# A change to a kernel

A Trainium2 kernel in raw Bass. Each change is traced through the code before it is run; then its result is given, and at the end why.

## The inputs

From the reference program:

~~~python
kernel_name = 'mk_flamingo_gated_d1_seqx_r8_256cd6'
~~~

The reference program's inputs, by name, type and shape:

~~~text
x: float32 [8, 256, 128]
ctx_512: float32 [8, 256, 64]
g_xattn: float32 [1]
g_ffn: float32 [1]
L0_xattn_Wk: float32 [128, 128]
L0_xattn_bk: float32 [128]
L0_xattn_Wq: float32 [128, 128]
L0_xattn_bq: float32 [128]
L0_xattn_Wv: float32 [128, 128]
L0_xattn_bv: float32 [128]
L0_xattn_Wck: float32 [64, 128]
L0_xattn_bck: float32 [128]
L0_xattn_Wcq: float32 [128, 128]
L0_xattn_bcq: float32 [128]
L0_xattn_Wcv: float32 [64, 128]
L0_xattn_bcv: float32 [128]
L0_xattn_Wp: float32 [128, 128]
L0_xattn_bp: float32 [128]
L0_ffn_w1: float32 [8, 512, 128]
L0_ffn_w2: float32 [8, 128, 256]
L0_ffn_router_w: float32 [8, 128]
~~~

## The kernel

This version passes the check below. Parts that the changes do not touch are left out, as marked.

~~~python
from contextlib import ExitStack
import concourse.bass as bass
from concourse import mybir
F32 = mybir.dt.float32
F32R = mybir.dt.float32r
BF16 = mybir.dt.bfloat16
ALU = mybir.AluOpType
ACT = mybir.ActivationFunctionType
AX_X = mybir.AxisListType.X
P = 128
NB, T, C = 8, 256, 128
CC = 64
H, D = 16, 8
QT = T // P
NTILE = NB * QT
STEPS = 8
GH = 4
QUAD = P // GH
SCALE = float(D) ** -0.5
MASKED = -1e30
BF16_ONES = 0x3F803F80
EPS = 1e-5
NP = 3
PART_ROWS = NP * D
ROWS = 96
MROWS = ROWS + 3
Q, K, QC, KC = range(4)
NE, INTER, TOPK = 8, 256, 2
CHUNK = 512
NTOK = NB * T
NCHUNK = NTOK // CHUNK
CT = CHUNK // P
IT = INTER // P
WCOLS = 2 * INTER + IT * C
def gated_attention_experts(nc, x, ctx_in, gates, wqk, wck, bqk, wv, wcv, wp, bvp, w12t, rwt, ones_in, scratch, out):
    with ExitStack() as es, ExitStack() as stacks:
        def kept(name, shape, dt=F32):
            return es.enter_context(nc.sbuf_tensor(name, shape, dt))
        def sb(name, shape, dt=F32):
            return es.enter_context(nc.sbuf_tensor(name, shape, dt))
        def stack_sb(name, shape, dt):
            return stacks.enter_context(nc.sbuf_tensor(name, shape, dt))
        def sem(name):
            return es.enter_context(nc.semaphore(name))
        x_all = kept("x_all", [P, NTILE, C])
        tgate = kept("tgate", [P, 2])
        ident = kept("ident", [P, P])
        identb = kept("identb", [P, P], BF16)
        minus_half = kept("minus_half", [P, CT])
        w_hi = kept("w_hi", [P, NE, WCOLS], F32R)
        w_lo = kept("w_lo", [P, NE, WCOLS], F32R)
        rw_sb = kept("rw_sb", [P, NE])
        w_stage = sb("w_stage", [P, WCOLS])
        wqk_sb = sb("wqk_sb", [P, 3, C])
        wck_sb = sb("wck_sb", [CC, C])
        bqk_sb = sb("bqk_sb", [P, 4])
        wv_sb = sb("wv_sb", [P, C])
        wcv_sb = sb("wcv_sb", [CC, C])
        wp_sb = sb("wp_sb", [P, C])
        bvp_sb = sb("bvp_sb", [P, 3, C])
        gate_sb = sb("gate_sb", [P, 2])
# ... lines 62 to 79 left out
        o_sb = sb("o_sb", [P, 2, 2 * T])
        rden = sb("rden", [P, 2, QT, GH])
        ynorm = sb("ynorm", [P, 2, QT, GH, D])
        y_sb = sb("y_sb", [P, QT, C])
        yT = sb("yT", [P, T])
        proj_b = sb("proj_b", [P, QT, C])
        qstack, kstack = [], []
        for par in range(2):
# ... lines 88 to 98 left out
        logit = sb("logit", [P, CT, NE])
        top = sb("top", [P, CT])
        total = sb("total", [P, CT])
        expo = sb("expo", [P, CT, NE])
        prob = sb("prob", [P, CT, NE])
        earlier = sb("earlier", [P, NE, NE])
# ... lines 105 to 115 left out
        y_hi = sb("y_hi", [P, 2, IT, CHUNK], F32R)
        y_lo = sb("y_lo", [P, 2, IT, CHUNK], F32R)
        out_t = sb("out_t", [P, CHUNK])
        psum = es.enter_context(nc.psum_tensor("psum", [P, 8, 512], F32))
# ... lines 120 to 122 left out
        bank_t = psum[:, 5, :]
# ... lines 124 to 129 left out
        bank_turn = psum[:, 6, :]
# ... lines 131 to 134 left out
        const_pool, const_dve = sem("const_pool"), sem("const_dve")
# ... lines 136 to 155 left out
        normed = sem("normed")
        y_turned, y_copied, projected = sem("y_turned"), sem("y_copied"), sem("projected")
        x1_step = sem("x1_step")
# ... lines 159 to 163 left out
        x_turned, x_rounded, x_copied, x_split = sem("x_turned"), sem("x_rounded"), sem("x_copied"), sem("x_split")
        routed, shifted_logits, expo_done, route_step = sem("routed"), sem("shifted_logits"), sem("expo_done"), sem("route_step")
        comb_step, comb_turned, comb_copied = sem("comb_step"), sem("comb_turned"), sem("comb_copied")
        comb_spread = sem("comb_spread")
        gate_ready, gate_read = sem("gate_ready"), sem("gate_read")
        up_ready, up_read = sem("up_ready"), sem("up_read")
        y_ready, y_rounded, y_split = sem("y_ready"), sem("y_rounded"), sem("y_split")
        gated_done = sem("gated_done")
        down_done = sem("down_done")
        out_ready, out_copied, out_turned, out_added, stored = (
            sem("out_ready"), sem("out_copied"), sem("out_turned"), sem("out_added"), sem("stored"))
        ROUTE = 12
        NORM = 2 * CT + 1 + CT
        def group(s):
            return s % 2, GH * (s // 2)
        LEAD, TURN = 3, 2
        FRONT_SLOTS = [(0, 3), (1, 0), (1, 2), (2, 0), (2, 2), (3, 0), (3, 2)]
        def front_bank(b, item):
            if isinstance(b, int) and b == 0:
                return [bank_f, bank_f, bank_o, bank_t, bank_a[0], bank_a[1], bank_b[0]][item]
            return bank_f
        def pe_turn_x(pe, pc):
            pe.wait_ge(norm_step, NORM * (pc + 1))
            if not isinstance(pc, int) or pc > 0:
                pe.wait_ge(out_added, pc)
                pe.wait_ge(comb_copied, pc)
            for t in range(CT):
                mm = nc.tensor.transpose(bank_turn[:, P * t:P * (t + 1)], xn2[:, t, :], ident[:, :])
            mm.then_inc(x_turned, 1)
        def pe_route(pe, pc):
            pe.wait_ge(x_copied, pc + 1)
            for t in range(CT):
                mm = nc.tensor.matmul(bank_turn[:, NE * t:NE * (t + 1)], x_t[:, P * t:P * (t + 1)], rw_sb[:, :],
                                      start=True, stop=True)
            mm.then_inc(routed, 1)
        def pe_turn_comb(pe, pc):
            pe.wait_ge(comb_step, 2 * pc + 2)
            pe.nop(nofuse=True)
            for t in range(CT):
                mm = nc.tensor.transpose(bank_turn.bitcast(BF16)[0:3 * NE, P * t:P * (t + 1)],
                                         combparts[:, t, :, :].rearrange("p c e -> p (c e)"), identb[:, :])
            mm.then_inc(comb_turned, 1)
        def pe_turn_sum(pe, c):
            pe.wait_ge(out_copied, c + 2)
            if not isinstance(c, int) or c < NCHUNK - 1:
                pe.wait_ge(comb_copied, c + 2)
            for t in range(CT):
                mm = nc.tensor.transpose(bank_turn[:, P * t:P * (t + 1)], out_t[:, P * t:P * (t + 1)], ident[:, :])
            mm.then_inc(out_turned, 1)
        def pe_down(pe, c, e, k):
            n = (c * NE + e) * IT + k
            pe.wait_ge(y_split, n + 5)
            if e == 0 and k == 0:
                pe.wait_ge(out_copied, c + 1)
            col = 2 * INTER + C * k
            for i, (w, yy) in enumerate(((w_hi, y_hi), (w_hi, y_lo), (w_lo, y_hi))):
                mm = nc.tensor.matmul(bank_out, w[:, e, col:col + C], yy[:, e % 2, k, :],
                                      start=e + k + i == 0, stop=e == NE - 1 and k == IT - 1 and i == 2)
            mm.then_inc(down_done, 1)
            if e == NE - 1 and k == IT - 1:
                pe.wait_ge(down_done, n + 5)
                pe.sem_inc(out_ready, 1)
        def pe_chunk(pe, c, first=False, last=False):
            tok = bass.ds(c * CHUNK, CHUNK)
            pe.wait_ge(x_split, c + 1)
            def up(e, k):
                n = (c * NE + e) * IT + k
                for bank, col, read, ready in ((bank_gate[k], P * k, gate_read, gate_ready),
                                               (bank_up[k], INTER + P * k, up_read, up_ready)):
                    if first and e == 0:
                        pe.wait_ge(maxed if read is gate_read else exped, NB * STEPS * GH)
                    pe.wait_ge(read, n + 1)
                    for i, (w, xx) in enumerate(((w_hi, x_hi), (w_hi, x_lo), (w_lo, x_hi))):
                        mm = nc.tensor.matmul(bank, w[:, e, col:col + P], xx[:, tok], start=i == 0, stop=i == 2)
                    mm.then_inc(ready, 1)
            for e in range(NE):
                for k in range(IT):
                    up(e, k)
                    if k == 0:
                        if first and e == 0:
                            pe.wait_ge(consts, 6)
                            pe.wait_ge(m_copied, NB * STEPS)
                        if first and e == 1:
                            pe.wait_ge(o_copied, NB * 4)
                        if e == 0:
                            pe.wait_ge(comb_copied, c + 1)
                        if not (first and e < 2):
                            pe.wait_ge(y_ready, (c * NE + e - 1) * IT)
                        pe.nop(nofuse=True)
                        nc.tensor.matmul(bank_comb[e % 2], pick[:, e, :], comb_t[:, tok], start=True, stop=True)\
                            .then_inc(comb_spread, 1)
                    if first and (e, k) == (0, 0):
                        pe_turn_out(pe, NB - 1, 3)
                    if first and (e, k) == (0, 1):
                        pe_turn_y(pe, NB - 1)
                    if first and (e, k) == (1, 0):
                        pe_project(pe, NB - 1)
                        pe.wait_ge(x1_step, 2 * NB)
                    if e > 0:
                        pe_down(pe, c, e - 1, k)
                    elif not first:
                        pe_down(pe, c - 1, NE - 1, k)
                    if (e, k) == (1, 1) and not first:
                        pe_turn_sum(pe, c - 1)
                    if not last:
                        if (e, k) == (2, 1):
                            pe_turn_x(pe, c + 1)
# ... lines 271 to 274 left out
        def dve_norm_chunk(dve, pc, piece):
            if piece == 0:
                for t in range(CT):
                    nc.vector.bn_stats(stats2[:, t, :], x_all[:, CT * pc + t, :]).then_inc(norm_step, 1)
            elif piece == 1:
                dve.wait_ge(norm_step, NORM * pc + CT)
                dve.nop(nofuse=True)
# ... lines 282 to 294 left out
        def dve_copy_x(dve, pc):
            dve.wait_ge(x_rounded, pc + 1)
            if not isinstance(pc, int) or pc > 0:
                dve.wait_ge(routed, pc)
                dve.wait_ge(x_split, pc)
            nc.vector.tensor_copy(x_t[:, :], bank_turn).then_inc(x_copied, 1)
        def dve_route(dve, pc, piece):
            step = ROUTE * pc
# ... lines 303 to 305 left out
            if piece == 0:
# ... lines 307 to 309 left out
                nc.vector.tensor_tensor(logit[:, :, :], r, top[:, :].unsqueeze(2).to_broadcast([P, CT, NE]),
                                        ALU.subtract).then_inc(shifted_logits, 1)
            elif piece == 1:
                dve.wait_ge(expo_done, pc + 1)
                nc.vector.tensor_reduce(top[:, :], expo[:, :, :], AX_X, ALU.add).then_inc(route_step, 1)
                dve.wait_ge(route_step, step + 2)
                nc.vector.reciprocal(total[:, :], top[:, :]).then_inc(route_step, 1)
# ... lines 317 to 353 left out
            else:
                dve.wait_ge(comb_turned, pc + 1)
                nc.vector.tensor_copy(comb_t[:, bass.ds(pc * CHUNK, CHUNK)],
                                      bank_turn.bitcast(BF16)[0:3 * NE, 0:CHUNK]).then_inc(comb_copied, 1)
        def dve_add_sum(dve, c):
            dve.wait_ge(out_turned, c + 2)
            for t in range(CT):
                op = nc.vector.scalar_tensor_tensor(out=x_all[:, CT * c + t, :],
                                                    in0=bank_turn[:, P * t:P * (t + 1)],
                                                    scalar=tgate[:, 1:2], in1=x_all[:, CT * c + t, :],
                                                    op0=ALU.mult, op1=ALU.add)
            op.then_inc(out_added, 1)
        PREPARE = {(0, 0): (dve_norm_chunk, 0), (0, 1): (dve_norm_chunk, 1), (1, 0): (dve_norm_chunk, 2), (1, 1): (dve_norm_chunk, 3),
                   (3, 0): (dve_copy_x,), (4, 0): (dve_route, 0), (5, 0): (dve_route, 1), (5, 1): (dve_route, 2),
                   (6, 0): (dve_route, 3), (6, 1): (dve_route, 4), (7, 0): (dve_route, 5)}
        def dve_chunk(dve, c, first=False, last=False):
            for e in range(NE):
                for k in range(IT):
                    n = (c * NE + e) * IT + k
                    if first and (e, k) == (1, 0):
                        dve_residual(dve, NB - 1)
                    dve.wait_ge(up_ready, n + 1)
                    dve.wait_ge(gate_read, n + 3)
# ... lines 377 to 379 left out
                    dve.wait_ge(comb_spread, c * NE + e + 1)
                    dve.wait_ge(y_split, n + 1)
                    nc.vector.tensor_tensor(y[:, e % 2, k, :], gated[:, k, :], bank_comb[e % 2], ALU.mult)\
                        .then_inc(y_ready, 1)
                    if (e, k) == (2, 0) and not first:
                        dve_add_sum(dve, c - 1)
                    if not last and (e, k) in PREPARE:
                        step, *piece = PREPARE[e, k]
                        step(dve, c + 1, *piece)
        def act_round_x(act, pc):
            act.wait_ge(x_turned, pc + 1)
            nc.scalar.copy(x_hi[:, bass.ds(pc * CHUNK, CHUNK)], bank_turn).then_inc(x_rounded, 1)
        def act_exp_logits(act, pc):
            act.wait_ge(shifted_logits, pc + 1)
            nc.scalar.activation(expo[:, :, :], logit[:, :, :], ACT.Exp).then_inc(expo_done, 1)
        def act_copy_sum(act, c):
            act.wait_ge(out_ready, c + 1)
            act.wait_ge(out_turned, c + 1)
            nc.scalar.copy(out_t[:, :], bank_out).then_inc(out_copied, 1)
        def act_chunk(act, c, first=False, last=False):
            def round_y(e, k):
                n = (c * NE + e) * IT + k
                act.wait_ge(y_ready, n + 1)
                act.wait_ge(down_done, n + 1)
                nc.scalar.copy(y_hi[:, e % 2, k, :], y[:, e % 2, k, :]).then_inc(y_rounded, 1)
            for e in range(NE):
                for k in range(IT):
# ... lines 407 to 410 left out
                    if first and (e, k) == (0, 1):
                        act_copy_y(act, NB - 1)
                    if k == 1:
                        round_y(e, 0)
                    elif e > 0:
                        round_y(e - 1, 1)
                    if (e, k) == (1, 0) and not first:
                        act_copy_sum(act, c - 1)
                    if not last and (e, k) == (3, 0):
                        act_round_x(act, c + 1)
                    if not last and (e, k) == (4, 0):
                        act_exp_logits(act, c + 1)
            round_y(NE - 1, 1)
        def pool_root_experts(pool, pc):
            pool.wait_ge(norm_step, NORM * pc + 2 * CT + 1)
            nc.gpsimd.tensor_tensor(rstd2[:, :], vareps2[:, :], minus_half[:, :], ALU.pow).then_inc(rooted2, 1)
        def pool_split_x(pool, pc):
            pool.wait_ge(x_rounded, pc + 1)
            pool.wait_ge(x_copied, pc + 1)
            nc.gpsimd.tensor_tensor(x_lo[:, bass.ds(pc * CHUNK, CHUNK)], x_t[:, :],
                                    x_hi[:, bass.ds(pc * CHUNK, CHUNK)].bitcast(F32), ALU.subtract)\
                .then_inc(x_split, 1)
        def pool_chunk(pool, c, first=False, last=False):
            for e in range(NE):
                for k in range(IT):
                    n = (c * NE + e) * IT + k
                    pool.wait_ge(y_rounded, n + 1)
                    pool.wait_ge(down_done, n + 1)
                    nc.gpsimd.tensor_tensor(y_lo[:, e % 2, k, :], y[:, e % 2, k, :],
                                            y_hi[:, e % 2, k, :].bitcast(F32), ALU.subtract).then_inc(y_split, 1)
                    if not last and (e, k) == (0, 1):
                        pool_root_experts(pool, c + 1)
                    if not last and (e, k) == (3, 1):
                        pool_split_x(pool, c + 1)
        def chunks(eng, run):
            run(eng, 0, first=True)
            with eng.Fori(1, NCHUNK - 1) as c:
                run(eng, c)
            run(eng, NCHUNK - 1, last=True)
        def pe_scores(pe, b, par, s):
            attn, h0 = group(s)
            for j in range(GH):
                if s == attn and j == 0:
                    pe.wait_ge(stacked[QC if attn else Q], 16 * NP * (b + 1))
                    pe.wait_ge(stacked[KC if attn else K], 16 * (b + 1))
                yield
                u = (b * STEPS + s) * GH + j
                if not (isinstance(u, int) and u < 2):
                    pe.wait_ge(maxed, u - 1)
                q = qstack[par][0:ROWS, attn, h0 + j, :]
                k = kstack[par][0:ROWS, attn, h0 + j, :]
                a = bank_a[j % 2]
                if attn == 0:
                    nc.tensor.matmul(a[:, 0:P], q[:, 0:P], k[:, 0:P], start=True, stop=False)
                    nc.tensor.matmul(a[:, 0:P], identb[:, :], mask_qk[:, :], start=False, stop=True)
                    nc.tensor.matmul(a[:, P:P + T], q[:, P:T], k[:, :], start=True, stop=True)
# ... lines 467 to 514 left out
        def pe_turn_max(pe, b, s):
            g = b * STEPS + s
            pe.wait_ge(msplit, 5 * (g + 1))
            if not (isinstance(g, int) and g == 0):
                pe.wait_ge(m_copied, g)
            for t in range(QT):
                mm = nc.tensor.transpose(bank_m[0:3 * GH, P * t:P * (t + 1)],
                                         mparts[:, s % 2, t, :, :].rearrange("p c h -> p (c h)"), identb[:, :])
            mm.then_inc(m_turned, 1)
        def pe_turn_out(pe, b, r):
            pair = b * 4 + r
            pe.wait_ge(o_copied, pair + 1)
            if r == 0 and not (isinstance(b, int) and b == 0):
                pe.wait_ge(x1_step, 2 * b)
            if r > 0:
                pe.wait_ge(normed, 3 * pair)
            for n in range(4):
                mm = nc.tensor.transpose(bank_t[:, P * n:P * (n + 1)], o_sb[:, r % 2, P * n:P * (n + 1)],
                                         ident[:, :])
            mm.then_inc(o_turned, 1)
        def pe_turn_y(pe, b):
            pe.wait_ge(normed, 3 * 4 * (b + 1))
            for t in range(QT):
                mm = nc.tensor.transpose(bank_t[:, P * t:P * (t + 1)], y_sb[:, t, :], ident[:, :])
            mm.then_inc(y_turned, 1)
        def pe_project(pe, b):
            pe.wait_ge(y_copied, b + 1)
            for t in range(QT):
                mm = nc.tensor.matmul(bank_t[:, P * t:P * (t + 1)], yT[:, P * t:P * (t + 1)], wp_sb[:, :],
                                      start=True, stop=True)
            mm.then_inc(projected, 1)
        def pe_front(pe, b, par, item):
            startup = isinstance(b, int) and b == 0
            bank = front_bank(b, item)
            if item == 0:
                if not startup:
                    pe.wait_ge(front_dve, 10 * b)
                pe.wait_ge(ln_step, 7 * (b + 1))
                for t in range(QT):
                    mm = nc.tensor.transpose(bank[:, P * t:P * (t + 1)], xn[:, t, :], ident[:, :])
            elif item <= 4:
                n = item - 1
                if n == 0:
                    pe.wait_ge(front_act, 5 * b + 1)
                elif not startup:
                    pe.wait_ge(front_dve, 10 * b + 2 * n - 1)
                if n == KC:
                    pe.wait_ge(ctx_loaded[par], 8 * (b - par) + 16)
                    pe.nop(nofuse=True)
                w, src = (wck_sb, ctxT[:, par, :]) if n == KC else (wqk_sb[:, n, :], xnT)
                mm = nc.tensor.matmul(bank[:, 0:T], w[:, :], src[:, :], start=True, stop=True)
            else:
                if not startup:
                    pe.wait_ge(front_dve, 10 * b + (7 if item == 5 else 9))
                src, w = (xnT, wv_sb) if item == 5 else (ctxT[:, par, :], wcv_sb)
                for t in range(QT):
                    mm = nc.tensor.matmul(bank[:, P * t:P * (t + 1)], src[:, P * t:P * (t + 1)], w[:, :],
                                          start=True, stop=True)
            mm.then_inc(front_filled, 1)
        def later(b, par, s, by):
            return (b, par, s + by) if s + by < STEPS else (b + 1, 1 - par, s + by - STEPS)
        def pe_batch(pe, b, par, first=False, last=False):
            for s in range(STEPS):
# ... lines 578 to 584 left out
                for j in range(GH):
# ... lines 586 to 605 left out
                    if last and (s, j) == (4, 1):
                        pe.wait_ge(front_dve, 10 * NB)
                        pe_turn_x(pe, 0)
                    if last and (s, j) == (5, 1):
# ... lines 610 to 612 left out
        def dve_statistics(dve, b):
            for t in range(QT):
                nc.vector.bn_stats(stats[:, t, :], x_all[:, QT * b + t, :]).then_inc(ln_step, 1)
            for t in range(QT):
                dve.wait_ge(ln_step, 7 * b + 1 + t)
                dve.nop(nofuse=True)
                nc.vector.bn_aggr(meanvar[:, t, :], stats[:, t, :]).then_inc(ln_step, 1)
            dve.wait_ge(ln_step, 7 * b + 4)
            nc.vector.tensor_scalar(vareps[:, :], meanvar[:, :, 1], EPS, None, ALU.add).then_inc(ln_step, 1)
        def dve_norm_x(dve, b):
            dve.wait_ge(rooted, b + 1)
            if not (isinstance(b, int) and b == 0):
                dve.wait_ge(front_filled, 7 * (b - 1) + 1)
            for t in range(QT):
                nc.vector.tensor_scalar(xn[:, t, :], x_all[:, QT * b + t, :], meanvar[:, t, 0:1], rstd[:, t:t + 1],
                                        ALU.subtract, ALU.mult).then_inc(ln_step, 1)
        def dve_max(dve, b, s):
            attn, _ = group(s)
            for j in range(GH):
# ... lines 632 to 643 left out
                yield
        def dve_front(dve, b, par, item):
            if 1 <= item <= 4:
                n = item - 1
                dve.wait_ge(front_act, 5 * b + 2 + n)
                nc.vector.scalar_tensor_tensor(out=resid[:, n, :], in0=front_bank(b, item)[:, 0:T], scalar=bqk_sb[:, n:n + 1],
                                               in1=part[:, n, 0, :], op0=ALU.add, op1=ALU.subtract)\
                    .then_inc(front_dve, 1)
                dve.wait_ge(front_dve, 10 * b + 2 * n + 1)
                nc.vector.tensor_copy(part[:, n, 1, :], resid[:, n, :]).then_inc(front_dve, 1)
            elif item in (5, 6):
                dve.wait_ge(front_filled, 7 * b + item + 1)
                if not isinstance(b, int) or b > 1:
                    dve.wait_ge(weighed, STEPS * (b - 1))
                attn = item - 5
                nc.vector.tensor_tensor(
                    vext[:, par, attn, :, :, 0:D],
                    front_bank(b, item)[:, 0:T].rearrange("p (t h d) -> p t h d", t=QT, d=D),
                    bvp_sb[:, attn, :].rearrange("p (h d) -> p h d", d=D).unsqueeze(1).to_broadcast([P, QT, H, D]),
                    ALU.add).then_inc(front_dve, 1)
        def dve_norm_out(dve, b, r):
            pair = b * 4 + r
            dve.wait_ge(o_turned, pair + 1)
            t = bank_t.rearrange("p (a t j f) -> p a t j f", a=2, t=QT, j=GH)
            nc.vector.reciprocal(rden[:, :, :, :], t[:, :, :, :, D]).then_inc(normed, 1)
            dve.wait_ge(normed, 3 * pair + 1)
            for attn in range(2):
                op = nc.vector.tensor_tensor(ynorm[:, attn], t[:, attn, :, :, 0:D],
                                             rden[:, attn].unsqueeze(3).to_broadcast([P, QT, GH, D]), ALU.mult)
            op.then_inc(normed, 1)
            dve.wait_ge(normed, 3 * pair + 2)
            if r == 0 and not (isinstance(b, int) and b == 0):
                dve.wait_ge(y_turned, b)
            nc.vector.tensor_tensor(y_sb[:, :, QUAD * r:QUAD * (r + 1)].rearrange("p t (j d) -> p t j d", d=D),
                                    ynorm[:, 0], ynorm[:, 1], ALU.add).then_inc(normed, 1)
        def dve_residual(dve, b):
            dve.wait_ge(projected, b + 1)
            nc.vector.tensor_tensor(proj_b[:, :, :], bank_t[:, 0:T].rearrange("p (t c) -> p t c", t=QT),
                                    bvp_sb[:, 2, :].unsqueeze(1).to_broadcast([P, QT, C]), ALU.add)\
                .then_inc(x1_step, 1)
            dve.wait_ge(x1_step, 2 * b + 1)
            for t in range(QT):
                op = nc.vector.scalar_tensor_tensor(out=x_all[:, QT * b + t, :], in0=proj_b[:, t, :],
                                                    scalar=tgate[:, 0:1], in1=x_all[:, QT * b + t, :],
                                                    op0=ALU.mult, op1=ALU.add)
            op.then_inc(x1_step, 1)
        PREPARE_FIRST = {(1, 1): (dve_norm_chunk, 0), (1, 3): (dve_norm_chunk, 1), (3, 1): (dve_norm_chunk, 2),
                         (3, 3): (dve_norm_chunk, 3), (4, 3): (dve_copy_x,), (5, 1): (dve_route, 0),
                         (5, 3): (dve_route, 1), (6, 0): (dve_route, 2), (6, 1): (dve_route, 3),
                         (6, 3): (dve_route, 4), (7, 1): (dve_route, 5)}
        def dve_batch(dve, b, par, first=False, last=False):
            for s in range(STEPS):
                ahead = None
                if not (last and s + LEAD >= STEPS):
                    ab, _, a_s = later(b, par, s, LEAD)
                    ahead = dve_max(dve, ab, a_s)
                for j in range(GH):
                    if ahead:
                        next(ahead)
                    if not last and (s, j) == (0, 0):
                        dve_statistics(dve, b + 1)
                    if not last and (s, j) == (0, 2):
                        dve_norm_x(dve, b + 1)
                    if not last and (s, j) in FRONT_SLOTS:
                        dve_front(dve, b + 1, 1 - par, FRONT_SLOTS.index((s, j)))
                    if j == 0 and s == 2 and not first:
                        dve_residual(dve, b - 1)
                    if j == 3:
                        if s % 2 == 0 and s > 0:
                            dve_norm_out(dve, b, s // 2 - 1)
                        elif s == 0 and not first:
                            dve_norm_out(dve, b - 1, 3)
                    if last and (s, j) in PREPARE_FIRST:
                        step, *piece = PREPARE_FIRST[s, j]
                        if step is dve_norm_chunk and piece == [0]:
                            dve.wait_ge(shifted, (NB - 1) * STEPS * GH)
                        step(dve, 0, *piece)
        def act_exp(act, b, s):
            attn, _ = group(s)
            width = P + T if attn == 0 else 2 * T
            g = b * STEPS + s
            for j in range(GH):
                act.wait_ge(shifted, GH * g + j + 1)
                if j == 0 and not (isinstance(g, int) and g < 2):
                    act.wait_ge(weighed, g - 1)
                nc.scalar.activation(probs[:, GH * (s % 2) + j, 0:width], bank_b[j % 2][:, 0:width], ACT.Exp,
                                     scale=SCALE).then_inc(exped, 1)
                yield
        def act_front(act, b, item):
            if item > 4:
                return
            act.wait_ge(front_filled, 7 * b + item + 1)
            if item == 0:
                nc.scalar.copy(xnT[:, :], front_bank(b, item)[:, 0:T]).then_inc(front_act, 1)
            else:
                n = item - 1
                if not isinstance(b, int) or b > 0:
                    act.wait_ge(parts_out[n], 16 * b)
                nc.scalar.activation(part[:, n, 0, :], front_bank(b, item)[:, 0:T], ACT.Identity, bias=bqk_sb[:, n:n + 1])\
                    .then_inc(front_act, 1)
        def act_copy_max(act, b, s):
            g = b * STEPS + s
            act.wait_ge(m_turned, g + 1)
            if not (isinstance(g, int) and g < 2):
                act.wait_ge(m_placed[s % 2], 16 * (b * 4 + s // 2))
            nc.scalar.copy(mrows[:, s % 2, :], bank_m[0:3 * GH, 0:T]).then_inc(m_copied, 1)
        def act_copy_out(act, b, r):
            act.wait_ge(weighed, b * STEPS + 2 * r + 2)
            if not (isinstance(b, int) and b == 0 and r < 2):
                act.wait_ge(o_turned, b * 4 + r - 1)
            nc.scalar.copy(o_sb[:, r % 2, :], bank_o).then_inc(o_copied, 1)
        def act_copy_y(act, b):
            act.wait_ge(y_turned, b + 1)
            nc.scalar.copy(yT[:, :], bank_t[:, 0:T]).then_inc(y_copied, 1)
        def act_weights_high(act, e):
            act.wait_ge(w_staged, 16 * (e + 1))
            nc.scalar.copy(w_hi[:, e, :], w_stage[:, :]).then_inc(w_hi_done, 1)
        def act_batch(act, b, par, first=False, last=False):
            for s in range(STEPS):
                e = act_exp(act, b, s)
                for j in range(GH):
                    next(e)
                    if j == 2:
                        if s % 2 == 0 and s > 0:
                            act_copy_out(act, b, s // 2 - 1)
                        elif s == 0 and not first:
                            act_copy_out(act, b - 1, 3)
                    if j == 3:
                        if not (last and s + TURN >= STEPS):
                            tb, _, ts = later(b, par, s, TURN)
                            act_copy_max(act, tb, ts)
                        if s == 1 and not first:
                            act_copy_y(act, b - 1)
                    if (s, j) == (4, 3):
                        act_weights_high(act, b)
                    if last and (s, j) == (4, 2):
                        act_round_x(act, 0)
                    if last and (s, j) == (5, 2):
                        act_exp_logits(act, 0)
                    if not last and (s, j) in FRONT_SLOTS:
                        act_front(act, b + 1, FRONT_SLOTS.index((s, j)))
        def pool_split_max(pool, b, s):
            g = b * STEPS + s
            n = 5 * g
            mp = mparts[:, s % 2]
            pool.wait_ge(maxed, GH * (g + 1))
            pool.nop(nofuse=True)
            nc.gpsimd.tensor_scalar(negmax[:, :, :], rowmax[:, s % 4], -1.0, None, ALU.mult).then_inc(msplit, 1)
            pool.wait_ge(msplit, n + 1)
            if not (isinstance(g, int) and g < 2):
                pool.wait_ge(m_turned, g - 1)
            pool.nop(nofuse=True)
            nc.gpsimd.tensor_copy(mp[:, :, 0, :], negmax[:, :, :]).then_inc(msplit, 1)
            pool.wait_ge(msplit, n + 2)
            nc.gpsimd.tensor_tensor(negres[:, :, :], negmax[:, :, :], mp[:, :, 0, :], ALU.subtract)\
                .then_inc(msplit, 1)
            pool.wait_ge(msplit, n + 3)
            pool.nop(nofuse=True)
            nc.gpsimd.tensor_copy(mp[:, :, 1, :], negres[:, :, :]).then_inc(msplit, 1)
            pool.wait_ge(msplit, n + 4)
            nc.gpsimd.tensor_tensor(mp[:, :, 2, :], negres[:, :, :], mp[:, :, 1, :], ALU.subtract)\
                .then_inc(msplit, 1)
        def pool_low(pool, b, n):
            pool.wait_ge(front_dve, 10 * b + 2 * n + 2)
            nc.gpsimd.tensor_tensor(part[:, n, 2, :], resid[:, n, :], part[:, n, 1, :], ALU.subtract)\
                .then_inc(low_done, 1)
        def pool_root(pool, b):
            pool.wait_ge(ln_step, 7 * b + 5)
            nc.gpsimd.tensor_tensor(rstd[:, :], vareps[:, :], minus_half[:, 0:QT], ALU.pow).then_inc(rooted, 1)
        def pool_weights_low(pool, e, half):
            pool.wait_ge(w_hi_done, e + 1)
            cols = slice(WCOLS // 2 * half, WCOLS // 2 * (half + 1))
            nc.gpsimd.tensor_tensor(w_lo[:, e, cols], w_stage[:, cols], w_hi[:, e, cols].bitcast(F32), ALU.subtract)\
                .then_inc(w_lo_done, 1)
        def pool_expert_constants(pool, n):
            if n == 0:
                pool.wait_ge(shifted, (NB - 1) * STEPS * GH)
                pool.nop(nofuse=True)
                nc.gpsimd.memset(earlier[:, :, :], 1.0).then_inc(consts, 1)
            elif n == 1:
                pool.wait_ge(consts, 1)
# ... lines 825 to 827 left out
            elif n == 2:
                nc.gpsimd.memset(pick[:, :, :], 0.0).then_inc(consts, 1)
            elif n < 3 + NP:
                pool.wait_ge(consts, n)
                nc.gpsimd.affine_select(out=pick[:, :, :], in_=pick[:, :, :], compare_op=ALU.not_equal, fill=1.0,
                                        base=-NE * (n - 3), pattern=[[-1, NE], [0, P]], channel_multiplier=1)\
                    .then_inc(consts, 1)
        def pool_batch(pool, b, par, first=False, last=False):
            for s in range(STEPS):
# ... lines 837 to 841 left out
                if not (last and s + LEAD >= STEPS):
                    ab, _, a_s = later(b, par, s, LEAD)
                    pool_split_max(pool, ab, a_s)
                if last:
                    pool_expert_constants(pool, s)
                    if s == 2:
                        pool_root_experts(pool, 0)
                    if s == 5:
                        pool_split_x(pool, 0)
                if s in (5, 6):
                    pool_weights_low(pool, b, s - 5)
        def sp_place_max(sp, b, par, s):
            attn, h0 = group(s)
            sp.wait_ge(m_copied, b * STEPS + s + 1)
            sp.dma_start(qstack[par][ROWS:MROWS, attn, h0:h0 + GH, :], mrows[:, s % 2, :])\
                .then_inc(m_placed[s % 2], 16)
        def sp_parts_out(sp, b, n):
            sp.wait_ge(low_done, 4 * b + n + 1)
            if not (isinstance(b, int) and b == 0):
                sp.nop(nofuse=True)
                sp.wait_ge(stacked[n], 16 * (NP if n in (Q, QC) else 1) * b)
            sp.dma_start(scratch[n].rearrange("a p t -> p a t"), part[:, n, :, :]).then_inc(parts_out[n], 16)
        def sp_stack(sp, b, par, n):
            attn = n // 2
            sp.wait_ge(parts_out[n], 16 * (b + 1))
            parts = scratch[n].rearrange("a (d h) t -> a d (h t)", d=D)
            if n in (K, KC):
                sp.dma_start(kstack[par][0:NP * PART_ROWS, attn, :, :].rearrange("p h t -> p (h t)"),
                             parts.unsqueeze(0).to_broadcast([NP, NP, D, H * T])).then_inc(stacked[n], 16)
            else:
                for a in range(NP):
                    rows = slice(PART_ROWS * a, PART_ROWS * (a + 1))
                    sp.dma_start(qstack[par][rows, attn, :, :].rearrange("p h t -> p (h t)"),
                                 parts[a].unsqueeze(0).to_broadcast([NP, D, H * T])).then_inc(stacked[n], 16)
        def sp_batch(sp, b, par, first=False, last=False):
# ... lines 877 to 904 left out
        def words(stack, rows, par):
            return stack[par][rows].rearrange("p a h t -> p (a h t)").bitcast(mybir.dt.uint32)
        def stack_zeros(eng, stack, par):
            return eng.memset(words(stack, slice(64, ROWS), par), 0)
        def batches(eng, run):
            run(eng, 0, 0, first=True)
            with eng.Fori(0, NB // 2 - 1) as i:
                run(eng, 2 * i + 1, 1)
                run(eng, 2 * i + 2, 0)
            run(eng, NB - 1, 1, last=True)
        with nc.Block() as block:
            @block.sync
            def _(sp):
# ... lines 918 to 928 left out
                sp.wait_ge(const_dve, 1)
                sp.wait_ge(const_pool, 10)
                for n in (Q, K):
                    sp_parts_out(sp, 0, n)
# ... lines 933 to 938 left out
                for s in range(TURN):
                    sp_place_max(sp, 0, 0, s)
                sp.wait_ge(const_pool, 12)
                batches(sp, sp_batch)
                with sp.Fori(0, NCHUNK) as c:
# ... lines 944 to 949 left out
            def _(pool):
                nc.gpsimd.memset(minus_half[:, :], -0.5).then_inc(const_pool, 1)
                nc.gpsimd.memset(ident[:, :], 0.0).then_inc(const_pool, 1)
                pool.wait_ge(const_pool, 2)
                nc.gpsimd.affine_select(out=ident[:, :], in_=ident[:, :], compare_op=ALU.not_equal, fill=1.0, base=0,
                                        pattern=[[-1, P]], channel_multiplier=1).then_inc(const_pool, 1)
                pool.wait_ge(const_pool, 3)
                for m in (identb, mask_qk, mask_kq):
                    nc.gpsimd.memset(m[:, :], 0.0).then_inc(const_pool, 1)
                pool.wait_ge(const_pool, 6)
                nc.gpsimd.affine_select(out=identb[:, :], in_=identb[:, :], compare_op=ALU.not_equal, fill=1.0,
                                        base=0, pattern=[[-1, P]], channel_multiplier=1).then_inc(const_pool, 1)
                nc.gpsimd.affine_select(out=mask_qk[:, :], in_=mask_qk[:, :], compare_op=ALU.is_ge, fill=MASKED,
                                        base=0, pattern=[[-1, P]], channel_multiplier=1).then_inc(const_pool, 1)
                nc.gpsimd.affine_select(out=mask_kq[:, :], in_=mask_kq[:, :], compare_op=ALU.is_ge, fill=MASKED,
                                        base=0, pattern=[[1, P]], channel_multiplier=-1).then_inc(const_pool, 1)
                pool_root(pool, 0)
                pool.wait_ge(rooted, 1)
                stack_zeros(nc.gpsimd, qstack, 0).then_inc(const_pool, 1)
                pool.wait_ge(const_pool, 10)
                for i in range(4):
                    pool_low(pool, 0, i)
                pool.wait_ge(low_done, 4)
                for stack in (qstack, kstack):
                    stack_zeros(nc.gpsimd, stack, 1).then_inc(const_pool, 1)
                pool.wait_ge(const_pool, 12)
                for s in range(LEAD):
                    pool_split_max(pool, 0, s)
                batches(pool, pool_batch)
                pool.nop().then_inc(y_split, 4)
                chunks(pool, pool_chunk)
            @block.scalar
            def _(act):
                act.wait_ge(gate_in, 16)
                nc.scalar.activation(tgate[:, :], gate_sb[:, :], ACT.Tanh).then_inc(gate_done, 1)
                act.wait_ge(qk_in, 32)
# ... lines 986 to 989 left out
                batches(act, act_batch)
                act_copy_out(act, NB - 1, 3)
                act.nop().then_inc(gate_read, 2)
                act.nop().then_inc(out_copied, 1)
# ... lines 994 to 1022 left out
            def _(pe):
                pe.wait_ge(const_pool, 3)
                pe_front(pe, 0, 0, 0)
                pe.wait_ge(qk_in, 32)
# ... lines 1027 to 1031 left out
                pe.wait_ge(front_dve, 10)
                pe.wait_ge(const_pool, 9)
                for s in range(LEAD):
                    for n, _step in enumerate(pe_scores(pe, 0, 0, s)):
# ... lines 1036 to 1048 left out
def kernel(**inputs):
# ... lines 1050 to 1052 left out
    def a(name):
        return np.asarray(inputs[name])
    def turned(w):
        return np.ascontiguousarray(w.reshape(*w.shape[:-1], H, D).swapaxes(-1, -2).reshape(w.shape))
# ... lines 1057 to 1073 left out
    args = {n: nc.dram_tensor(n, v.shape, mybir.dt.from_np(v.dtype), kind="ExternalInput").ap()
            for n, v in arrays.items()}
    args["scratch"] = [nc.dram_tensor(f"parts{n}", (NP, P, T), BF16, kind="Internal").ap() for n in range(4)]
    args["out"] = nc.dram_tensor("out", (P, NTILE, C), F32, kind="ExternalOutput").ap()
# ... lines 1078 to 1081 left out
~~~

## The check

Each version is built for the chip and then run in the instruction-level simulator with its race detector on. The run must end, and the outputs must be finite and agree with the reference within bounds. A version can fail by a data race, a semaphore race, a deadlock, NaN or inf, wrong values, a read of memory that it has not written, or a refusal by the build. The simulator fills memory that was never written with NaN and refuses most reads of bytes that still belong to an earlier tile.

## Change 1, to the kernel above

~~~diff
--- before.py
+++ after.py
@@ -1,3 +1,4 @@
+import math
 from contextlib import ExitStack
 import concourse.bass as bass
 from concourse import mybir
@@ -47,6 +48,7 @@
         ident = kept("ident", [P, P])
         identb = kept("identb", [P, P], BF16)
         minus_half = kept("minus_half", [P, CT])
+        euler = kept("euler", [P, CT, NE])
         w_hi = kept("w_hi", [P, NE, WCOLS], F32R)
         w_lo = kept("w_lo", [P, NE, WCOLS], F32R)
         rw_sb = kept("rw_sb", [P, NE])
@@ -177,13 +179,18 @@
         def group(s):
             return s % 2, GH * (s // 2)
         LEAD, TURN = 3, 2
-        FRONT_SLOTS = [(0, 3), (1, 0), (1, 2), (2, 0), (2, 2), (3, 0), (3, 2)]
+        FRONT_SLOTS = [(1, 0), (1, 1), (1, 3), (2, 1), (2, 3), (3, 1), (3, 3)]
+        FRONT_READ_SLOTS = [(s + (j + 1) // GH, (j + 1) % GH) for s, j in FRONT_SLOTS]
+        def tail_bank(b, r=3):
+            return bank_turn if isinstance(b, int) and b == NB - 1 and r == 3 else bank_t
         def front_bank(b, item):
             if isinstance(b, int) and b == 0:
                 return [bank_f, bank_f, bank_o, bank_t, bank_a[0], bank_a[1], bank_b[0]][item]
             return bank_f
         def pe_turn_x(pe, pc):
             pe.wait_ge(norm_step, NORM * (pc + 1))
+            if not isinstance(pc, int) or pc == 1:
+                pe.wait_ge(x1_step, 2 * NB)
             if not isinstance(pc, int) or pc > 0:
                 pe.wait_ge(out_added, pc)
                 pe.wait_ge(comb_copied, pc)
@@ -212,11 +219,13 @@
             mm.then_inc(out_turned, 1)
         def pe_down(pe, c, e, k):
             n = (c * NE + e) * IT + k
-            pe.wait_ge(y_split, n + 5)
+            pe.wait_ge(y_rounded, n + 1)
             if e == 0 and k == 0:
                 pe.wait_ge(out_copied, c + 1)
             col = 2 * INTER + C * k
-            for i, (w, yy) in enumerate(((w_hi, y_hi), (w_hi, y_lo), (w_lo, y_hi))):
+            for i, (w, yy) in enumerate(((w_hi, y_hi), (w_lo, y_hi), (w_hi, y_lo))):
+                if i == 2:
+                    pe.wait_ge(y_split, n + 5)
                 mm = nc.tensor.matmul(bank_out, w[:, e, col:col + C], yy[:, e % 2, k, :],
                                       start=e + k + i == 0, stop=e == NE - 1 and k == IT - 1 and i == 2)
             mm.then_inc(down_done, 1)
@@ -258,7 +267,7 @@
                         pe_turn_y(pe, NB - 1)
                     if first and (e, k) == (1, 0):
                         pe_project(pe, NB - 1)
-                        pe.wait_ge(x1_step, 2 * NB)
+                        pe.wait_ge(normed, 3 * (4 * NB - 1))
                     if e > 0:
                         pe_down(pe, c, e - 1, k)
                     elif not first:
@@ -389,9 +398,6 @@
         def act_round_x(act, pc):
             act.wait_ge(x_turned, pc + 1)
             nc.scalar.copy(x_hi[:, bass.ds(pc * CHUNK, CHUNK)], bank_turn).then_inc(x_rounded, 1)
-        def act_exp_logits(act, pc):
-            act.wait_ge(shifted_logits, pc + 1)
-            nc.scalar.activation(expo[:, :, :], logit[:, :, :], ACT.Exp).then_inc(expo_done, 1)
         def act_copy_sum(act, c):
             act.wait_ge(out_ready, c + 1)
             act.wait_ge(out_turned, c + 1)
@@ -418,8 +424,6 @@
                         act_copy_sum(act, c - 1)
                     if not last and (e, k) == (3, 0):
                         act_round_x(act, c + 1)
-                    if not last and (e, k) == (4, 0):
-                        act_exp_logits(act, c + 1)
             round_y(NE - 1, 1)
         def pool_root_experts(pool, pc):
             pool.wait_ge(norm_step, NORM * pc + 2 * CT + 1)
@@ -430,6 +434,9 @@
             nc.gpsimd.tensor_tensor(x_lo[:, bass.ds(pc * CHUNK, CHUNK)], x_t[:, :],
                                     x_hi[:, bass.ds(pc * CHUNK, CHUNK)].bitcast(F32), ALU.subtract)\
                 .then_inc(x_split, 1)
+        def pool_exp_logits(pool, pc):
+            pool.wait_ge(shifted_logits, pc + 1)
+            nc.gpsimd.tensor_tensor(expo[:, :, :], euler[:, :, :], logit[:, :, :], ALU.pow).then_inc(expo_done, 1)
         def pool_chunk(pool, c, first=False, last=False):
             for e in range(NE):
                 for k in range(IT):
@@ -442,6 +449,8 @@
                         pool_root_experts(pool, c + 1)
                     if not last and (e, k) == (3, 1):
                         pool_split_x(pool, c + 1)
+                    if not last and (e, k) == (4, 0):
+                        pool_exp_logits(pool, c + 1)
         def chunks(eng, run):
             run(eng, 0, first=True)
             with eng.Fori(1, NCHUNK - 1) as c:
@@ -529,18 +538,18 @@
             if r > 0:
                 pe.wait_ge(normed, 3 * pair)
             for n in range(4):
-                mm = nc.tensor.transpose(bank_t[:, P * n:P * (n + 1)], o_sb[:, r % 2, P * n:P * (n + 1)],
+                mm = nc.tensor.transpose(tail_bank(b, r)[:, P * n:P * (n + 1)], o_sb[:, r % 2, P * n:P * (n + 1)],
                                          ident[:, :])
             mm.then_inc(o_turned, 1)
         def pe_turn_y(pe, b):
             pe.wait_ge(normed, 3 * 4 * (b + 1))
             for t in range(QT):
-                mm = nc.tensor.transpose(bank_t[:, P * t:P * (t + 1)], y_sb[:, t, :], ident[:, :])
+                mm = nc.tensor.transpose(tail_bank(b)[:, P * t:P * (t + 1)], y_sb[:, t, :], ident[:, :])
             mm.then_inc(y_turned, 1)
         def pe_project(pe, b):
             pe.wait_ge(y_copied, b + 1)
             for t in range(QT):
-                mm = nc.tensor.matmul(bank_t[:, P * t:P * (t + 1)], yT[:, P * t:P * (t + 1)], wp_sb[:, :],
+                mm = nc.tensor.matmul(tail_bank(b)[:, P * t:P * (t + 1)], yT[:, P * t:P * (t + 1)], wp_sb[:, :],
                                       start=True, stop=True)
             mm.then_inc(projected, 1)
         def pe_front(pe, b, par, item):
@@ -664,7 +673,7 @@
         def dve_norm_out(dve, b, r):
             pair = b * 4 + r
             dve.wait_ge(o_turned, pair + 1)
-            t = bank_t.rearrange("p (a t j f) -> p a t j f", a=2, t=QT, j=GH)
+            t = tail_bank(b, r).rearrange("p (a t j f) -> p a t j f", a=2, t=QT, j=GH)
             nc.vector.reciprocal(rden[:, :, :, :], t[:, :, :, :, D]).then_inc(normed, 1)
             dve.wait_ge(normed, 3 * pair + 1)
             for attn in range(2):
@@ -678,7 +687,7 @@
                                     ynorm[:, 0], ynorm[:, 1], ALU.add).then_inc(normed, 1)
         def dve_residual(dve, b):
             dve.wait_ge(projected, b + 1)
-            nc.vector.tensor_tensor(proj_b[:, :, :], bank_t[:, 0:T].rearrange("p (t c) -> p t c", t=QT),
+            nc.vector.tensor_tensor(proj_b[:, :, :], tail_bank(b)[:, 0:T].rearrange("p (t c) -> p t c", t=QT),
                                     bvp_sb[:, 2, :].unsqueeze(1).to_broadcast([P, QT, C]), ALU.add)\
                 .then_inc(x1_step, 1)
             dve.wait_ge(x1_step, 2 * b + 1)
@@ -704,14 +713,14 @@
                         dve_statistics(dve, b + 1)
                     if not last and (s, j) == (0, 2):
                         dve_norm_x(dve, b + 1)
-                    if not last and (s, j) in FRONT_SLOTS:
-                        dve_front(dve, b + 1, 1 - par, FRONT_SLOTS.index((s, j)))
-                    if j == 0 and s == 2 and not first:
+                    if not last and (s, j) in FRONT_READ_SLOTS:
+                        dve_front(dve, b + 1, 1 - par, FRONT_READ_SLOTS.index((s, j)))
+                    if (s, j) == (2, 1) and not first:
                         dve_residual(dve, b - 1)
-                    if j == 3:
-                        if s % 2 == 0 and s > 0:
+                    if j == 0:
+                        if s % 2 == 1 and s > 1:
                             dve_norm_out(dve, b, s // 2 - 1)
-                        elif s == 0 and not first:
+                        elif s == 1 and not first:
                             dve_norm_out(dve, b - 1, 3)
                     if last and (s, j) in PREPARE_FIRST:
                         step, *piece = PREPARE_FIRST[s, j]
@@ -754,7 +763,7 @@
             nc.scalar.copy(o_sb[:, r % 2, :], bank_o).then_inc(o_copied, 1)
         def act_copy_y(act, b):
             act.wait_ge(y_turned, b + 1)
-            nc.scalar.copy(yT[:, :], bank_t[:, 0:T]).then_inc(y_copied, 1)
+            nc.scalar.copy(yT[:, :], tail_bank(b)[:, 0:T]).then_inc(y_copied, 1)
         def act_weights_high(act, e):
             act.wait_ge(w_staged, 16 * (e + 1))
             nc.scalar.copy(w_hi[:, e, :], w_stage[:, :]).then_inc(w_hi_done, 1)
@@ -778,8 +787,6 @@
                         act_weights_high(act, b)
                     if last and (s, j) == (4, 2):
                         act_round_x(act, 0)
-                    if last and (s, j) == (5, 2):
-                        act_exp_logits(act, 0)
                     if not last and (s, j) in FRONT_SLOTS:
                         act_front(act, b + 1, FRONT_SLOTS.index((s, j)))
         def pool_split_max(pool, b, s):
@@ -848,6 +855,7 @@
                         pool_root_experts(pool, 0)
                     if s == 5:
                         pool_split_x(pool, 0)
+                        pool_exp_logits(pool, 0)
                 if s in (5, 6):
                     pool_weights_low(pool, b, s - 5)
         def sp_place_max(sp, b, par, s):
@@ -973,6 +981,8 @@
                 for stack in (qstack, kstack):
                     stack_zeros(nc.gpsimd, stack, 1).then_inc(const_pool, 1)
                 pool.wait_ge(const_pool, 12)
+                nc.gpsimd.memset(euler[:, :, :], math.e).then_inc(const_pool, 1)
+                pool.wait_ge(const_pool, 13)
                 for s in range(LEAD):
                     pool_split_max(pool, 0, s)
                 batches(pool, pool_batch)
~~~

### Trace

1. The diff, hunk by hunk.
- `import math`; new SBUF tile `euler` [P, CT, NE], 128 bytes per partition.
- `FRONT_SLOTS` moved later; new `FRONT_READ_SLOTS`; new `tail_bank`, giving `bank_turn` for b == 7 and r == 3.
- `pe_turn_x`: new wait on `x1_step`.
- `pe_down`: waits `y_rounded`, order of products changed, `y_split` wait before i == 2.
- `pe_chunk`: `x1_step` wait replaced by `normed` >= 93.
- Logit Exp removed from ACT, added on Pool as `pow` (`pool_exp_logits`) in `pool_chunk` and `pool_batch`.
- `tail_bank` used in `pe_turn_out`, `pe_turn_y`, `pe_project`, `dve_norm_out`, `dve_residual`, `act_copy_y`.
- `dve_batch`: front, residual and norm_out slots moved.
- Pool start: memset of `euler`, `const_pool` to 13.

2. `euler`: who fills it before the first `pow`? `memset(euler..., math.e).then_inc(const_pool, 1)`, then `pool.wait_ge(const_pool, 13)`. Earlier increments: 1 + 1 + 1 + 3 + 3 = 9, `qstack` zeros 10, two more 12, so 13 is exact. Other waits on it are `>=` values up to 12. The write lands before any batch.

3. Is the `pow` legal and correct? All three operands are fp32 SBUF tiles, so Pool reaches them, and the kernel already issues `ALU.pow` on Pool for `rstd`. The base is in0 and the exponent in1, matching `vareps ** minus_half`. The logits have the row maximum subtracted, so e to a value <= 0 lies in (0, 1]; rounding e to fp32 costs about 3e-8 relative per unit of exponent. Values stay finite and close to Exp.

4. Hazards on `expo` and `logit`: Pool waits `shifted_logits >= pc + 1`, sent by the DVE subtract. DVE piece 1 waits `expo_done >= pc + 1`, so `logit` is not rewritten for the next chunk before Pool has read it. Old readers of `expo` are DVE route pieces ahead of the next subtract on a strict FIFO engine. The one increment per chunk remains.

5. Can the Pool placement lock? In the last batch at s == 5 Pool runs `pool_split_x`, then waits `shifted_logits` 1 from DVE (5,1). Does DVE need Pool before (5,1)? `pool_split_max` is skipped for s + 3 >= 8, so all splits were issued by s = 4. `expo_done` is needed only at DVE (5,3). In chunks, Pool's exp follows its (4,0) subtraction, which needs `y_rounded` from ACT at (4,1); DVE supplies y(4,0) and the (4,1) work before it waits at (5,0). ACT at (4,1) has no remaining tie to the logits. PE's pe_down(4,0), at PE (5,0), waits for Pool (4,0), itself ahead of the exp. No cycle.

6. `pe_down`: n = 0 waits `y_rounded >= 1`, unseeded, the same count Pool uses. Products 0 and 1 read `y_hi` only; product 2 reads `y_lo` after `y_split >= 5`, seeded by 4. At n = 15 the counts are 16 and 20. `start=e + k + i == 0` is still on the first product issued, and `stop` on i == 2. Sum of the same three products; accumulation remains inside one open group. ACT and Pool reuse of y slots waits `down_done`, sent after all three.

7. Does the early `w_lo` read lose its cover? The first pe_down uses expert 0, written in batch 0, long before `x_split` 1 which `pe_chunk` waits for. Expert 7's halves are issued in Pool's last batch at s 5 and 6; pe_down for experts 0 to 6 has waited `y_split` values beyond the seed before expert 7 is read. Covered.

8. `tail_bank` on bank 6. In chunk 0 at (0,0), PE waits `comb_copied >= 1` before `pe_turn_out(pe, NB - 1, 3)`. The chain x_rounded, x_copied, routed, comb_turned, comb_copied ends all chunk-0 readers of `bank_turn`. `pe_turn_out` writes 4 x 128 = 512 columns, one bank. DVE reads through `tail_bank(b, r)` with b = 7, r = 3; `pe_turn_y` waits `normed` 96; ACT's copy waits `y_turned`; `pe_project` waits `y_copied` 8; DVE's residual waits `projected` 8. Writers and readers all choose the same bank. Calls for b - 1 = 6 get `bank_t` everywhere, and symbolic b gives `bank_t`.

9. Next writer of bank 6: `pe_turn_x` for chunk 1 at (2,1), now behind `x1_step >= 16`, so the residual's bank read is over. `pe_turn_sum` is excluded by `not first`. DVE issues that residual at (1,0) and PE projects at (1,0), hence no lock. In the loop the wait is already satisfied.

10. Does `normed >= 93` free `bank_t` for `pe_down`? The alias of `bank_out` is left out; suppose it is bank 5. The last `bank_t` use is pair 30 (b = 7, r = 2), whose third increment makes 93. ACT's copy for b = 6 was seen through `y_copied` and the residual for b = 6 through `x1_step >= 14` in `pe_turn_out(7, 0)`. All readers are finished.

11. Front slots. Read slots become (1,1), (1,2), (2,0), (2,2), (3,0), (3,2), (4,0). Item 2 on ACT at (1,3) follows DVE's item 1 at (1,2); item 3 at (2,1) follows (2,0); item 4 at (2,3) follows (2,2); item 5 at (3,1) follows (3,0); item 6 at (3,3) follows (3,2). The `front_dve` waits 10b+1, +3, +5, +7, +9 are each met by the preceding read slot. If PE uses the same list (its lines are left out), there is no inversion. Next-batch scores begin at s = 5, after (4,0).

12. Is `vext` seen in time, given item 0 with its `front_dve` wait is later? The last batch has no next-batch front item, so weighing there cannot rest on that wait; the DVE writes at (4,0) precede later `maxed` increments on the FIFO engine.

13. DVE output slots: s = 1 gives norm_out(b-1, 3); s = 3, 5, 7 give r = 0, 1, 2. Each pair once, in order. Residual b-1 at (2,1) precedes r = 0 at (3,0). ACT's `act_copy_y` at (1,3) follows norm_out at (1,0). PE's exact slots and `pool_low`'s slots are left out, so a wait cycle there cannot be wholly excluded; no printed line shows one.

14. Forecast: no fault follows from the printed lines. The riskiest new access is the tail's use of bank 6 before chunk 1's transposes; `pe.wait_ge(x1_step, 2 * NB)` in `pe_turn_x` closes it. The residual doubt is a deadlock through the unseen PE and Pool slots.

Verdict before the run: it passes the check (chance of passing: 80 in 100).

### Result

The version passed the check.

## Why change 1 passed

A near version failed with a data race:

~~~text
RaceCondition: Serialization hazard (Pool instruction with Q7 core 0 writing SBUF partitions 64-79 then Pool instruction with Q7 core 4 writing SBUF partitions 64-79): the earlier instruction is Pool instruction #22 and engine Pool is only synchronized with Pool instructions through #20 when the current instruction issues; two Q7 cores both reading, or both writing, the same 16 SBUF partitions at the same time can corrupt data and hang the Pool engine (seen on trn2 hardware). Make the Pool engine wait for the earlier instruction's completion before it issues the current one.
Earlier instruction:
[cut]
~~~

From that version to this one:

~~~diff
--- before.py
+++ after.py
@@ -981,4 +981,5 @@
                 for stack in (qstack, kstack):
                     stack_zeros(nc.gpsimd, stack, 1).then_inc(const_pool, 1)
+                pool.wait_ge(const_pool, 12)
                 nc.gpsimd.memset(euler[:, :, :], math.e).then_inc(const_pool, 1)
                 pool.wait_ge(const_pool, 13)
~~~

The riskiest place is the new `nc.gpsimd.memset(euler[:, :, :], math.e)` beside the Pool zero fills. `stack_zeros` writes `slice(64, ROWS)`, which is partitions 64 to 95. Counted from that start partition, Q7 core 0 writes 64-79. `euler` starts at partition 0 and spans all 128, so there core 4 writes 64-79. Different cores thus write the same 16 partitions in neighbouring Pool instructions.

Issue order on Pool does not hold one core back for another. The Trainium skill's GPSIMD Engine Reference says consecutive Pool instructions are no barrier between the cores. The exact rule that decides here, that two cores must not both write the same 16 partitions at once even for different tiles, comes from the message.

The passing version has `pool.wait_ge(const_pool, 12)` between the two. By the code's count, 9 constant increments, one for the first `qstack` zeros and two for the parity 1 zeros make 12, so both fills have completed before the memset issues. The near version lacks only that line and fails with core 0 against core 4 on partitions 64-79. Its earlier instruction, #22, is likely the `kstack` fill. The later `pool.wait_ge(const_pool, 13)` comes after the memset, so it could not help.

On a chip. No chip run of this version is shown, and a pass in the simulator leaves that open.

The trace in hindsight. The forecast was right, but the trace did not close the real risk. Step 2 came nearest: its total of 12 before `euler` is correct, yet it used the count only to show that the tile is filled before its first read. It never asked what the memset follows on Pool, and never compared start partitions 64 and 0. Step 14 named the bank 6 reuse as the riskiest access and did not weigh this one.

Step 10 supposed the place of `bank_out`. Steps 11 to 13 rested on left-out PE and Pool slots, and step 4 on left-out route pieces. The pass settles the deadlock doubt of steps 13 and 14 for the simulator, and shows no race reported there on those banks or tiles.

To carry over. When a Pool instruction is added beside another whose operand starts at a different partition, work out which Q7 core serves each 16 partitions in both, even for unrelated tiles, and check that a wait for the earlier one's completion stands before the new one.
